# A change to a kernel

A Trainium2 kernel in raw Bass. Each change is traced through the code before it is run; then its result is given, and at the end why.

## The inputs

From the reference program:

~~~python
kernel_name = 'mk_prb_d1_jaxref_r8_7ed714'
~~~

The reference program's inputs, by name, type and shape:

~~~text
L0_attn_x: float32 [4, 512, 128]
L0_attn_nm_w1: float32 [128, 128]
L0_attn_nm_b1: float32 [128]
L0_attn_nm_w2: float32 [128, 128]
L0_attn_nm_b2: float32 [128]
L0_attn_q_w: float32 [128, 128]
L0_attn_q_b: float32 [128]
L0_attn_k_w: float32 [128, 128]
L0_attn_k_b: float32 [128]
L0_attn_v_w: float32 [128, 128]
L0_attn_v_b: float32 [128]
L0_ffn_gamma: float32 [128]
L0_ffn_beta: float32 [128]
L0_ffn_Wr: float32 [128, 8]
L0_ffn_br: float32 [8]
L0_ffn_W1: float32 [8, 128, 512]
L0_ffn_b1: float32 [8, 512]
L0_ffn_W2: float32 [8, 512, 128]
L0_ffn_b2: float32 [8, 128]
~~~

## The kernel

This version passes the check below. Parts that the changes do not touch are left out, as marked.

~~~python
import concourse.bass as bass
from concourse import mybir
from contextlib import ExitStack
def build(nc, x, nm_w1, nm_b1, nm_w2, nm_b2, q_w, q_b, k_w, k_b, v_w, v_b,
          gamma, beta, Wr, br, W1, b1, W2, b2, out):
    f32 = mybir.dt.float32
    i32 = mybir.dt.int32
    u32 = mybir.dt.uint32
    bf16 = mybir.dt.bfloat16
    f16 = mybir.dt.float16
    ALU = mybir.AluOpType
    ACT = mybir.ActivationFunctionType
    AX = mybir.AxisListType.X
    P = 128
    B, S, H = x.shape
    E, _, F = W1.shape
    K = 2
    N = B * S
    TB = S // P
    NT = N // P
    TK = NT * K
    FC = F // P
    HALF = 32
    WIN = P + 2 * HALF
    CH = WIN - P
    PADK = (TB + 1) * P
    EPS = 1e-5
    SCALE = float(H) ** -0.5
    NEG = -1e30
    ROW = H + 2
    G0, GD = H, H + 1
    NW = N * K // P
    NP = NW + E - 1
# ... lines 34 to 39 stand in the diff
    UG = 8
    CFIRST = 8
# ... lines 42 to 51 left out
    with ctx:
        def sb(name, shape, dt=f32):
            return ctx.enter_context(nc.sbuf_tensor(name, shape, dt))
        def sem(name):
            return ctx.enter_context(nc.semaphore(name))
        ident = sb("ident", [P, P])
# ... lines 58 to 65 stand in the diff
        iota_p = sb("iota_p", [P, 1])
        told_v = sb("told_v", [P, TK], f16)
        iota_s = sb("iota_s", [P, P, UG], f16)
        iota_j = sb("iota_j", [P, NP])
        iota_l = sb("iota_l", [P, NP])
# ... lines 71 to 73 left out
        w2_sb = sb("w2_sb", [H, H])
        wkqv = sb("wkqv", [H, 3, H])
        w2T = sb("w2T", [H, H])
# ... lines 77 to 85 stand in the diff
        cols = sb("cols", [P, NR])
        brows = sb("brows", [E * FC, P])
# ... lines 88 to 94 left out
        x_sb = sb("x_sb", [P, NT, H])
        xn = sb("xn", [P, NT, H])
        zrow = sb("zrow", [P, NT, ROW])
# ... lines 98 to 105 stand in the diff
        scaled = sb("scaled", [P, NT, E])
        lg = sb("lg", [P, NT, E])
# ... lines 108 to 126 left out
        didx = sb("didx", [P, NW], i32)
        gidx = sb("gidx", [P, NW], i32)
        kth = sb("kth", [P, NW], i32)
        kthf = sb("kthf", [P, NW])
        didxp = sb("didxp", [P, WP])
# ... lines 132 to 160 left out
        xnT = tmp[:, 0:B * S].rearrange("p (b s) -> p b s", b=B)
# ... lines 162 to 174 left out
        bank = [ctx.enter_context(nc.psum_tensor(f"bank{i}", [P, 512], f32)) for i in range(8)]
        def tiles(i):
            return bank[i][:, :].rearrange("p (t c) -> p t c", t=TB)
# ... lines 178 to 187 stand in the diff
        told_ps = bank[4][:, 0:NW]
        bias_ps = bank[4][:, NW:NW + FC * NP].rearrange("p (c j) -> p c j", c=FC)
# ... lines 190 to 197 stand in the diff
        yk_in = [sem(f"yk_in{b}") for b in range(B)]
        w1c_in = [sem(f"w1c_in{i}") for i in range(4)]
        (gb_in, wr_in, br_in, rows_in, brows_in, b1e_in, b2_in, w1_in, w2_in, wkqv_in, vb_in, W2_in, z_out,
# ... lines 201 to 220 stand in the diff
            return slice(TB * b, TB * b + TB)
# ... lines 222 to 228 left out
        def _(sp):
# ... lines 230 to 259 left out
            for i, ts in enumerate(PARTS):
                sp.wait_ge(out_ok, i + 1)
                sp.dma_start(ot[:, ts, :], acc[:, ts, :]).then_inc(stored, 16)
            sp.wait_ge(stored, 16 * len(PARTS))
        @block.gpsimd
# ... lines 265 to 325 stand in the diff
                g.indirect_dma_start(ysel[:, :], bass.IndirectOffsetOnAxis(ap=pidx[:, j:j + 1], axis=0),
                                     ys[:, j, :], None, bounds_check=K * N - 1, oob_is_err=False).then_inc(y_out, 16)
        @block.vector
        def _(dve):
# ... lines 330 to 343 left out
            def norm_stats(b):
# ... lines 345 to 347 left out
                last.then_inc(stat, 1)
                dve.wait_ge(stat, 2 * b + 1)
                for t in range(TB * b, TB * b + TB):
# ... lines 351 to 395 stand in the diff
            last.then_inc(best_ok, 1)
            dve.wait_ge(best_ok, 1)
            v_.tensor_tensor(rel[:, :, :], best[:, :, :], best[:, :, 0:1].to_broadcast([P, NT, E]),
# ... lines 399 to 413 left out
            v_.tensor_reduce(esum[:, :], erel[:, :, :], AX, ALU.add).then_inc(esum_ok, 1)
            dve.wait_ge(esum_ok, 1)
            v_.reciprocal(zrow[:, :, G0], esum[:, :]).then_inc(esum_ok, 1)
# ... lines 417 to 425 stand in the diff
                ins.then_inc(place_step, 1)
                dve.wait_ge(place_step, steps[0])
# ... lines 428 to 438 left out
            then(v_.tensor_scalar(pos_r[:, :], pos[:, :], P - 1, None, ALU.bitwise_and))
            with nc.allow_low_precision("whole numbers below 128 are exact in float16"):
                v_.tensor_copy(wf[:, :], pos_w[:, :])
# ... lines 442 to 447 stand in the diff
                v_.tensor_tensor(told[:, :, :, :], in_win[:, :, :, :],
                                 told_v[:, :].rearrange("p (g u) -> p g u", u=UG).unsqueeze(2).to_broadcast(wide),
                                 ALU.mult).then_inc(told_ok, 1)
# ... lines 451 to 454 left out
            def maxima(b):
                for h in range(2):
                    dve.wait_ge(s_t, 2 * b + h + 1)
                    v_.tensor_reduce(nmax[:, b % 2, 2 * h:2 * h + 2], s_ps[b % 2][h][:, :, 0:WIN], AX, ALU.max,
# ... lines 459 to 466 stand in the diff
                v_.reciprocal(pinv[:, b % 2, :], psums[:, b % 2, :]).then_inc(pinv_ok, 1)
            def attended(b):
                dve.wait_ge(base_ok, 2 * b + 2)
                dve.wait_ge(pinv_ok, b + 1)
                dve.wait_ge(pv_t, b + 1)
                for i in range(TB):
# ... lines 473 to 517 stand in the diff
                                     count[:, 0:E - 1].unsqueeze(1).to_broadcast([P, NP, E - 1]), ALU.mult).then_inc(rows_step, 1)
                elif step == 1:
# ... lines 520 to 539 left out
                elif step == 7:
                    dve.wait_ge(rows_step, 7)
                    v_.tensor_reduce(seld[:, :], sel[:, :, :].rearrange("p e j -> p j e"), AX, ALU.add)
                    v_.tensor_tensor(under[:, :], under[:, :], over[:, :], ALU.add).then_inc(rows_step, 1)
                elif step == 8:
# ... lines 545 to 550 stand in the diff
                    dve.wait_ge(y_t, j - 3)
                for c in range(FC - 1):
                    last = v_.tensor_scalar(hT[:, j % 4, c, :], h_ps[j % 3][:, c, :], minb[:, c, j:j + 1],
                                            nmaxb[:, c, j:j + 1], ALU.add, ALU.max)
                last.then_inc(hT_ok, 1)
# ... lines 556 to 563 left out
            def constant_step(i):
# ... lines 565 to 569 left out
                else:
                    dve.wait_ge(csum_ok, i)
# ... lines 572 to 579 stand in the diff
                    relu_step(j + 2)
# ... lines 581 to 586 stand in the diff
                if j == CSTEPS + 2:
# ... lines 588 to 594 stand in the diff
                                                ALU.add).then_inc(c_ok, 1)
            dve.wait_ge(c_ok, NT)
# ... lines 597 to 602 left out
        def _(act):
            a_ = nc.scalar
            for i, src in enumerate((gamma, beta)):
                act.dma_start(rows[i:i + 1, :], src.unsqueeze(0)).then_inc(gb_in, 16)
            act.dma_start(wr_sb[:, :], Wr).then_inc(wr_in, 16)
# ... lines 608 to 626 stand in the diff
            def keys(b):
                act.wait_ge(k_t, b + 1)
                a_.activation(kT[:, b, HALF:HALF + S], k_ps[:, :], ACT.Identity, bias=kqb[:, 0:1]).then_inc(k_ok, 1)
            def queries(b):
                act.wait_ge(q_t, b + 1)
                a_.activation(qT[:, b, :], q_ps[:, :], ACT.Identity, bias=qbs[:, 0:1], scale=SCALE).then_inc(q_ok, 1)
            act.wait_ge(cols_t, 1)
            a_.activation(cols[:, 0:2], cols_ps[:, 0:2], ACT.Copy).then_inc(cols_ok, 1)
# ... lines 635 to 681 stand in the diff
                    for i in (2 * h, 2 * h + 1):
                        last = a_.activation(prob[:, b % 2, i, :], s_ps[b % 2][h][:, i % 2, 0:WIN], ACT.Exp,
                                             bias=nmax[:, b % 2, i:i + 1], accum_out=psums[:, b % 2, i:i + 1])
                    last.then_inc(prob_ok, 1)
            def probs_turned(b):
                act.wait_ge(pT_t, b + 1)
                a_.activation(pTa[:, :, :], pTa_ps, ACT.Copy).then_inc(pTa_ok, 1)
            def window_turned(w):
                act.wait_ge(win_t, w + 1)
                a_.activation(xgT[:, w, :], win_ps, ACT.Identity,
                              bias=cols[:, BE:BE + 1], scale=cols[:, GA:GA + 1]).then_inc(xgT_ok, 1)
            def relu_last(j):
# ... lines 694 to 697 left out
                act.wait_ge(g_ok, j + 1)
                a_.activation(hT[:, j % 4, FC - 1, :], hT[:, j % 4, FC - 1, :], ACT.Identity,
# ... lines 700 to 721 stand in the diff
                    known.update(zip(range(j, NP), experts_of(j, min(GR, NP - j), mybir.EngineType.Activation)))
                if j + LEAD < NW:
# ... lines 724 to 728 left out
                a_.activation(ys[:, j, :], y_ps[j % 2], ACT.Copy,
                              scale=gatep[:, bass.ds(j + E - 1 - known[j], 1)]).then_inc(ys_ok, 1)
# ... lines 731 to 733 left out
                              yt[:, TB * b + TB // 2:TB * b + TB, :, :]).then_inc(yk_in[b], 16)
# ... lines 735 to 762 stand in the diff
                pe.wait_ge(k_ok, b) if b >= 1 else pe.wait_ge(fold_ok, 1)
                t_.matmul(k_ps[:, :], fold[:, 0, :], h1T[:, b, HALF:HALF + S], start=True, stop=True).then_inc(k_t, 1)
            def queries(b):
                pe.wait_ge(q_ok, b) if b >= 1 else pe.wait_ge(rb1_ok, 1)
                t_.matmul(q_ps[:, :], fold[:, 1, :], h1T[:, b, HALF:HALF + S], start=True, stop=True).then_inc(q_t, 1)
            def values(b):
# ... lines 769 to 776 stand in the diff
                    if i == TB - 1:
                        last.then_inc(v_t, 1)
                if b == B - 1:
                    last.then_inc(v4_t, 1)
# ... lines 781 to 786 stand in the diff
                                     mask[:, i:i + 1, :].to_broadcast([P, NT - i, E]),
                                     start=False, stop=i == NT - 1, skip_group_check=True)
                last.then_inc(rank_t, 1)
# ... lines 790 to 797 left out
            def scores(b):
                if b == 0:
                    pe.wait_ge(fold_ok, 1)
                    pe.wait_ge(vb_ok, 1)
# ... lines 802 to 807 stand in the diff
                pe.wait_ge(q_ok, b + 1)
                for h in range(2):
                    for i in (2 * h, 2 * h + 1):
                        t_.matmul(s_ps[b % 2][h][:, i % 2, 0:WIN], qT[:, b, i * P:(i + 1) * P],
                                  kT[:, b, i * P:i * P + WIN], start=True, stop=False)
                        last = t_.matmul(s_ps[b % 2][h][:, i % 2, 0:WIN], identb[:, :], band[:, i, :], start=False, stop=True)
                    last.then_inc(s_t, 1)
            def turn_probs(b):
                pe.wait_ge(prob_ok, 2 * b + 2)
                if b >= 1:
# ... lines 818 to 824 stand in the diff
                    last = t_.transpose(pTb_ps[0:CH, i, :], prob[:, b % 2, i, P:WIN], ident[:, :])
                last.then_inc(pT_t, 1)
            def attend(b):
                pe.wait_ge(pTa_ok, b + 1)
# ... lines 829 to 834 stand in the diff
                last.then_inc(pv_t, 1)
            def pair_biases():
                pe.wait_ge(oh8_ok, 1)
                pe.wait_ge(b1e_in, 16)
                for c in range(FC):
                    last = t_.matmul(bias_ps[:, c, :], b1e[:, c * P:(c + 1) * P], oh8[:, :], start=True, stop=True)
                last.then_inc(bias_t, 1)
            def turn_window(w):
# ... lines 843 to 918 stand in the diff
                    known.update(zip(range(j, NP), experts_of(j, min(GR, NP - j), mybir.EngineType.PE)))
# ... lines 920 to 931 left out
            def second(j):
# ... lines 933 to 936 left out
                for c in range(FC):
                    last = t_.matmul(y_ps[j % 2], hT[:, j % 4, c, :],
                                     W2s[:, bass.ds(known[j], 1), c, :].rearrange("p o h -> p (o h)"),
# ... lines 940 to 950 stand in the diff
                if j + LEAD < NW:
                    turn_window(j + LEAD)
# ... lines 953 to 980 left out
~~~

## The check

Each version is built for the chip and then run in the instruction-level simulator with its race detector on. The run must end, and the outputs must be finite and agree with the reference within bounds. A version can fail by a data race, a semaphore race, a deadlock, NaN or inf, wrong values, a read of memory that it has not written, or a refusal by the build. The simulator fills memory that was never written with NaN and refuses most reads of bytes that still belong to an earlier tile.

## Change 1, to the kernel above

~~~diff
--- before.py
+++ after.py
@@ -34,6 +34,7 @@
     WP = NP + E - 1
     NOWHERE = float(1 << 20)
     WARMUP = 26
+    WARMER = 26
     MID = N * K // 2
     LEAD = 4
     GR = 8
@@ -58,8 +59,7 @@
         upper = sb("upper", [P, P], bf16)
         ones = sb("ones", [P, P], bf16)
         ones_f = sb("ones_f", [P, P])
-        expo = sb("expo", [P, 2, TB])
-        center = sb("center", [P, P])
+        expo = sb("expo", [P, NT])
         identb = sb("identb", [P, P], bf16)
         band = sb("band", [P, TB, WIN], bf16)
         iota_e = sb("iota_e", [P, E])
@@ -77,9 +77,9 @@
         fold = sb("fold", [H, 3, H])
         wr_sb = sb("wr_sb", [H, E])
         wg = sb("wg", [H, E])
-        wgc = sb("wgc", [H, E])
         br_bc = sb("br_bc", [P, E])
         vb_bc = sb("vb_bc", [P, H])
+        vb_sb = sb("vb_sb", [P, H])
         NR = 6
         GA, BE, NB1, NB2, QB, KB = range(NR)
         rows = sb("rows", [NR, H])
@@ -98,8 +98,10 @@
         acc = sb("acc", [P, NT, H])
         stats = sb("stats", [P, NT, 6])
         mv = sb("mv", [P, NT, 2])
-        var2 = sb("var2", [P, B, 2, TB])
-        root = sb("root", [P, B, 2, TB])
+        var = sb("var", [P, NT])
+        root = sb("root", [P, NT])
+        var2 = sb("var2", [P, NT])
+        root2 = sb("root2", [P, NT])
         nmr = sb("nmr", [P, NT])
         sdev = sb("sdev", [P, NT])
         r2 = sb("r2", [P, NT])
@@ -178,10 +180,10 @@
         cols_ps, brow_ps = bank[5][:, 0:NR], bank[5][:, 0:E * FC]
         w2T_ps = bank[7][:, 0:H]
         fold_ps = bank[0][:, 0:3 * H].rearrange("p (a c) -> p a c", a=3)
-        wgc_ps, sums_ps = bank[1][:, 0:E], bank[1][:, E:2 * E]
+        sums_ps = bank[4][:, NT * E:NT * E + E]
         kqb_ps, vb_ps = bank[1][:, 2 * E:2 * E + 2], bank[1][:, H:2 * H]
-        x_ps = [tiles(i) for i in (3, 2)]
-        xT_ps, h1_ps, k_ps, q_ps = tiles(3), bank[2], bank[7], bank[5]
+        xT_ps = [tiles(i) for i in (3, 6)]
+        h1_ps, k_ps, q_ps = bank[2], bank[7], bank[5]
         v_ps, v4_ps = [tiles(i) for i in (6, 5)], tiles(7)
         logit_ps = bank[4][:, 0:NT * E].rearrange("p (t e) -> p t e", e=E)
         rank_ps = bank[6][:, 0:(NT + 1) * E].rearrange("p (t e) -> p t e", e=E)
@@ -190,8 +192,8 @@
         s_ps = [[bank[i][:, :].rearrange("p (t c) -> p t c", t=2) for i in two] for two in ((0, 1), (2, 3))]
         pTa_ps, pTb_ps, pv_ps = tiles(7), tiles(6), tiles(5)
         h_ps = [tiles(i) for i in (0, 1, 2)]
-        last_ps = [bank[i][:, 0:P] for i in (6, 7)]
-        y_ps = [bank[i][:, 0:H] for i in (3, 5)]
+        last_ps = [bank[i][:, 0:P] for i in (3, 7)]
+        y_ps = [bank[i][:, 0:H] for i in (6, 5)]
         win_ps, c_ps = bank[4][:, 0:P], bank[4][:, P:P + H]
         x_in = [sem(f"x_in{b}") for b in range(B)]
         xg_in = [sem(f"xg_in{i}") for i in range(NW)]
@@ -201,20 +203,20 @@
          y_out, stored,
          ) = [sem(n) for n in (
              "gb_in wr_in br_in rows_in brows_in b1e_in b2_in w1_in w2_in wkqv_in vb_in W2_in z_out y_out stored ").split()]
-        (ident_ok, const_step, consts, iotas, zeros_ok, warm_ok, stat, xn_dve, rows_step, var_ok, root_ok, post, r2_ok, xn_act, z_ok,
-         cols_t, cols_ok, wg_ok, wgc_t, wgc_ok, w2T_t, w2T_ok, brb_ok, fold_t, fold_ok, kqb_t, kqb_ok, vb_ok,
-         brow_t, rb1_ok, x_t, xT_ok, xn_t, xnT_ok, logit_t, scaled_ok, lg_ok, best_ok, idx_ok, rel_ok, erel_ok,
+        (ident_ok, const_step, consts, iotas, slots_ok, zeros_ok, warm_ok, stat, xn_dve, rows_step, var_ok, root_ok, post, r2_ok, xn_act, z_ok,
+         cols_t, cols_ok, wg_ok, w2T_t, w2T_ok, brb_ok, fold_t, fold_ok, kqb_t, kqb_ok, vb_ok,
+         brow_t, rb1_ok, xn_t, xnT_act, xnT_dve, logit_t, scaled_ok, lg_ok, best_ok, idx_ok, rel_ok, erel_ok,
          esum_ok, gate_ok, onehot, mask_ok, rank_t, place_step, told_ok, in_slot_ok, told_t, gidx_ok, ej_ok,
-         oh8_ok, pidx_ok, bias_t, bias_ok, h1_t, h1_ok, k_t, k_ok, q_t, q_ok, v_t, v_ok, v4_t, v4_ok, s_t,
+         oh8_ok, pidx_ok, bias_t, bias_ok, h1_t, h1_ok, k_t, k_ok, q_t, q_ok, v_t, v_dve, v_act, v4_t, v4_ok, s_t,
          nmax_ok, prob_ok, pT_t, pTa_ok, pTb_ok, pinv_ok, pv_t, base_ok, acc_ok, win_t, xgT_ok, gatep_ok, h_t,
-         hT_ok, g_ok, hl_ok, y_t, ys_ok, csum_ok, c_t, c_ok, ctot_ok, sum_ok, out_ok,
+         hT_ok, g_ok, hl_ok, y_t, ys_ok, csum_ok, c_t, c_ok, ctot_ok, vbb_ok, vadd_ok, sum_ok, out_ok,
          ) = [sem(n) for n in (
-             "ident_ok const_step consts iotas zeros_ok warm_ok stat xn_dve rows_step var_ok root_ok post r2_ok xn_act z_ok cols_t "
-             "cols_ok wg_ok wgc_t wgc_ok w2T_t w2T_ok brb_ok fold_t fold_ok kqb_t kqb_ok vb_ok brow_t rb1_ok x_t "
-             "xT_ok xn_t xnT_ok logit_t scaled_ok lg_ok best_ok idx_ok rel_ok erel_ok esum_ok gate_ok onehot "
+             "ident_ok const_step consts iotas slots_ok zeros_ok warm_ok stat xn_dve rows_step var_ok root_ok post r2_ok xn_act z_ok cols_t "
+             "cols_ok wg_ok w2T_t w2T_ok brb_ok fold_t fold_ok kqb_t kqb_ok vb_ok brow_t rb1_ok "
+             "xn_t xnT_act xnT_dve logit_t scaled_ok lg_ok best_ok idx_ok rel_ok erel_ok esum_ok gate_ok onehot "
              "mask_ok rank_t place_step told_ok in_slot_ok told_t gidx_ok ej_ok oh8_ok pidx_ok bias_t bias_ok h1_t "
-             "h1_ok k_t k_ok q_t q_ok v_t v_ok v4_t v4_ok s_t nmax_ok prob_ok pT_t pTa_ok pTb_ok pinv_ok pv_t "
-             "base_ok acc_ok win_t xgT_ok gatep_ok h_t hT_ok g_ok hl_ok y_t ys_ok csum_ok c_t c_ok ctot_ok sum_ok "
+             "h1_ok k_t k_ok q_t q_ok v_t v_dve v_act v4_t v4_ok s_t nmax_ok prob_ok pT_t pTa_ok pTb_ok pinv_ok pv_t "
+             "base_ok acc_ok win_t xgT_ok gatep_ok h_t hT_ok g_ok hl_ok y_t ys_ok csum_ok c_t c_ok ctot_ok vbb_ok vadd_ok sum_ok "
              "out_ok ").split()]
         block = ctx.enter_context(nc.Block())
         def of(b):
@@ -265,61 +267,68 @@
         def _(pool):
             g = nc.gpsimd
             g.memset(ident[:, :], 0.0)
-            g.memset(expo[:, :, :], -0.5).then_inc(const_step, 1)
+            g.memset(expo[:, :], -0.5).then_inc(const_step, 1)
             pool.wait_ge(const_step, 1)
             g.affine_select(out=ident[:, :], in_=ident[:, :], compare_op=ALU.not_equal, fill=1.0,
-                            base=0, pattern=[[-1, P]], channel_multiplier=1).then_inc(ident_ok, 1)
-            g.memset(center[:, :], -1.0 / P).then_inc(const_step, 1)
-            pool.wait_ge(const_step, 2)
-            g.affine_select(out=center[:, :], in_=center[:, :], compare_op=ALU.not_equal, fill=1.0 - 1.0 / P,
                             base=0, pattern=[[-1, P]], channel_multiplier=1).then_inc(ident_ok, 1)
             def numbers(to, pattern, per_row=0, base=0):
                 return g.iota(to, pattern=pattern, base=base, channel_multiplier=per_row,
                               allow_small_or_imprecise_dtypes=True)
+            g.memset(upper[:, :], 0.0).then_inc(const_step, 1)
+            g.memset(identb[:, :], 0.0).then_inc(const_step, 1)
             g.memset(band[:, :, :], 0.0).then_inc(const_step, 1)
+            pool.wait_ge(const_step, 2)
+            g.affine_select(out=upper[:, :], in_=upper[:, :], compare_op=ALU.is_ge, fill=1.0,
+                            base=0, pattern=[[-1, P]], channel_multiplier=1)
+            pool.wait_ge(const_step, 3)
+            g.affine_select(out=identb[:, :], in_=identb[:, :], compare_op=ALU.not_equal, fill=1.0,
+                            base=0, pattern=[[-1, P]], channel_multiplier=1).then_inc(consts, 1)
             numbers(iota_e[:, :], [[1, E]])
             numbers(iota_p[:, :], [[0, 1]], 1)
-            numbers(told_v[:, :], [[1, TK]], TK, -MID)
-            numbers(iota_s[:, :, :], [[1, P], [0, UG]]).then_inc(iotas, 1)
+            numbers(told_v[:, :], [[1, TK]], TK, -MID).then_inc(iotas, 1)
             def roots(b):
                 pool.wait_ge(var_ok, b + 1)
-                g.tensor_tensor(root[:, b, :, :], var2[:, b, :, :], expo[:, :, :], ALU.pow).then_inc(root_ok, 1)
+                g.tensor_tensor(root[:, of(b)], var[:, of(b)], expo[:, of(b)], ALU.pow).then_inc(root_ok, 1)
+            def reach(step):
+                if step == 0:
+                    pool.wait_ge(const_step, 4)
+                    g.affine_select(out=band[:, :, :], in_=band[:, :, :], compare_op=ALU.is_ge, fill=NEG,
+                                    base=0, pattern=[[0, TB], [1, WIN]], channel_multiplier=-1).then_inc(const_step, 1)
+                elif step == 1:
+                    pool.wait_ge(const_step, 5)
+                    g.affine_select(out=band[:, :, :], in_=band[:, :, :], compare_op=ALU.is_ge, fill=NEG,
+                                    base=2 * HALF, pattern=[[0, TB], [-1, WIN]], channel_multiplier=1).then_inc(const_step, 1)
+                else:
+                    pool.wait_ge(const_step, 6)
+                    g.memset(band[:, 0, 0:HALF], NEG)
+                    g.memset(band[:, TB - 1, HALF + P:WIN], NEG).then_inc(consts, 1)
+            reach(0)
             roots(0)
-            g.memset(upper[:, :], 0.0).then_inc(const_step, 1)
             roots(1)
-            pool.wait_ge(const_step, 4)
-            g.affine_select(out=upper[:, :], in_=upper[:, :], compare_op=ALU.is_ge, fill=1.0,
-                            base=0, pattern=[[-1, P]], channel_multiplier=1).then_inc(consts, 1)
             roots(2)
             roots(3)
+            pool.wait_ge(var_ok, B + 1)
+            g.tensor_tensor(root2[:, :], var2[:, :], expo[:, :], ALU.pow).then_inc(root_ok, 1)
+            reach(1)
+            reach(2)
+            numbers(iota_s[:, :, :], [[1, P], [0, UG]]).then_inc(slots_ok, 1)
+            numbers(iota_j[:, :], [[1, NP]])
+            numbers(iota_l[:, :], [[P, NP]], 1).then_inc(iotas, 1)
+            pool.wait_ge(r2_ok, 1)
+            pool.wait_ge(xn_act, 2)
+            pool.wait_ge(xn_dve, 2)
             for b in range(B):
-                pool.wait_ge(xn_dve, b) if b in (1, 2) else pool.wait_ge(xn_act, b // 2 + 1)
-                pool.wait_ge(r2_ok, b + 1)
                 for t in range(TB * b, TB * b + TB):
                     last = g.tensor_tensor(zrow[:, t, 0:H], xn[:, t, :], r2[:, t:t + 1].to_broadcast([P, H]), ALU.mult)
                 last.then_inc(z_ok, 1)
-            numbers(iota_j[:, :], [[1, NP]])
-            numbers(iota_l[:, :], [[P, NP]], 1)
-            g.memset(identb[:, :], 0.0).then_inc(const_step, 1)
-            pool.wait_ge(const_step, 5)
-            g.affine_select(out=identb[:, :], in_=identb[:, :], compare_op=ALU.not_equal, fill=1.0,
-                            base=0, pattern=[[-1, P]], channel_multiplier=1)
-            g.affine_select(out=band[:, :, :], in_=band[:, :, :], compare_op=ALU.is_ge, fill=NEG,
-                            base=0, pattern=[[0, TB], [1, WIN]], channel_multiplier=-1).then_inc(const_step, 1)
-            pool.wait_ge(const_step, 6)
-            g.affine_select(out=band[:, :, :], in_=band[:, :, :], compare_op=ALU.is_ge, fill=NEG,
-                            base=2 * HALF, pattern=[[0, TB], [-1, WIN]], channel_multiplier=1).then_inc(const_step, 1)
-            pool.wait_ge(const_step, 7)
-            g.memset(band[:, 0, 0:HALF], NEG)
-            g.memset(band[:, TB - 1, HALF + P:WIN], NEG).then_inc(consts, 1)
+            for i in range(2 * B):
+                ts = slice(TB // 2 * i, TB // 2 * i + TB // 2)
+                g.tensor_tensor(acc[:, ts, :], x_sb[:, ts, :], xn[:, ts, :], ALU.add).then_inc(base_ok, 1)
             pool.wait_ge(z_out, 16)
             pool.wait_ge(gidx_ok, 1)
             for i in range(NW):
                 g.indirect_dma_start(xg[:, i, :], None, zd[:, :],
                                      bass.IndirectOffsetOnAxis(ap=gidx[:, i:i + 1], axis=0)).then_inc(xg_in[i], 16)
-                if i < 2 * B:
-                    ts = slice(TB // 2 * i, TB // 2 * i + TB // 2)
-                    g.tensor_tensor(acc[:, ts, :], x_sb[:, ts, :], xn[:, ts, :], ALU.add).then_inc(base_ok, 1)
             pool.wait_ge(pidx_ok, 1)
             for j in range(NP):
                 pool.wait_ge(ys_ok, j + 1)
@@ -351,45 +360,45 @@
                     last = v_.bn_aggr(mv[:, t, :], stats[:, t, :])
                 last.then_inc(stat, 1)
                 dve.wait_ge(stat, 2 * b + 2)
-                v_.tensor_scalar(var2[:, b, 0, :], mv[:, of(b), 1], EPS, None, ALU.add)
-                v_.tensor_scalar(var2[:, b, 1, :], mv[:, of(b), 1], 1.0 + EPS, EPS * EPS, ALU.mult,
-                                 ALU.add).then_inc(var_ok, 1)
-            def norm_scales(b):
+                v_.tensor_scalar(var[:, of(b)], mv[:, of(b), 1], EPS, None, ALU.add).then_inc(var_ok, 1)
+            def center_scaled(b):
                 dve.wait_ge(root_ok, b + 1)
-                v_.scalar_tensor_tensor(nmr[:, of(b)], mv[:, of(b), 0], -1.0, root[:, b, 0, :], ALU.mult,
+                v_.scalar_tensor_tensor(nmr[:, of(b)], mv[:, of(b), 0], -1.0, root[:, of(b)], ALU.mult,
                                         ALU.mult).then_inc(post, 1)
-                v_.tensor_tensor(sdev[:, of(b)], var2[:, b, 0, :], root[:, b, 0, :], ALU.mult).then_inc(post, 1)
-                dve.wait_ge(post, 2 * b + 2)
-                v_.tensor_tensor(r2[:, of(b)], sdev[:, of(b)], root[:, b, 1, :], ALU.mult).then_inc(r2_ok, 1)
             def normed(b):
                 dve.wait_ge(root_ok, b + 1)
-                for i in range(TB):
-                    t = TB * b + i
-                    last = v_.tensor_scalar(xn[:, t, :], x_sb[:, t, :], mv[:, t, 0:1], root[:, b, 0, i:i + 1],
+                for t in range(TB * b, TB * b + TB):
+                    last = v_.tensor_scalar(xn[:, t, :], x_sb[:, t, :], mv[:, t, 0:1], root[:, t:t + 1],
                                             ALU.subtract, ALU.mult)
                 last.then_inc(xn_dve, 1)
+            def xn_turned(b):
+                dve.wait_ge(xn_t, b + 1)
+                v_.tensor_copy(xnT[:, b, :], xT_ps[b % 2].rearrange("p t c -> p (t c)")).then_inc(xnT_dve, 1)
             norm_stats(0)
             norm_stats(1)
-            norm_scales(0)
+            center_scaled(0)
             norm_stats(2)
-            norm_scales(1)
+            center_scaled(1)
             norm_stats(3)
-            norm_scales(2)
-            normed(1)
+            v_.tensor_scalar(var2[:, :], mv[:, :, 1], 1.0 + EPS, EPS * EPS, ALU.mult, ALU.add).then_inc(var_ok, 1)
             normed(2)
-            dve.wait_ge(root_ok, B)
+            normed(3)
+            v_.tensor_tensor(sdev[:, :], var[:, :], root[:, :], ALU.mult).then_inc(post, 1)
+            xn_turned(2)
+            dve.wait_ge(root_ok, B + 1)
+            dve.wait_ge(post, 3)
+            v_.tensor_tensor(r2[:, :], sdev[:, :], root2[:, :], ALU.mult).then_inc(r2_ok, 1)
+            xn_turned(3)
             dve.wait_ge(logit_t, 1)
             dve.wait_ge(br_in, 16)
-            dve.wait_ge(wgc_ok, 1)
             v_.tensor_tensor(br_bc[:, :], br_bc[:, :], sums_ps, ALU.add).then_inc(brb_ok, 1)
-            v_.tensor_tensor(scaled[:, :, :].rearrange("p (b t) e -> p b t e", b=B),
-                             logit_ps.rearrange("p (b t) e -> p b t e", b=B),
-                             root[:, :, 1, :].unsqueeze(3).to_broadcast([P, B, TB, E]), ALU.mult).then_inc(scaled_ok, 1)
+            dve.wait_ge(r2_ok, 1)
+            v_.tensor_tensor(scaled[:, :, :], logit_ps, r2[:, :].unsqueeze(2).to_broadcast([P, NT, E]),
+                             ALU.mult).then_inc(scaled_ok, 1)
             dve.wait_ge(brb_ok, 1)
             dve.wait_ge(scaled_ok, 1)
             v_.tensor_tensor(lg[:, :, :], scaled[:, :, :], br_bc[:, :].unsqueeze(1).to_broadcast([P, NT, E]),
                              ALU.add).then_inc(lg_ok, 1)
-            norm_scales(3)
             dve.wait_ge(lg_ok, 1)
             for t in range(NT):
                 last = v_.max(best[:, t, :], lg[:, t, :])
@@ -417,9 +426,6 @@
             dve.wait_ge(esum_ok, 2)
             v_.scalar_tensor_tensor(zrow[:, :, GD], erel[:, :, 1], -1.0, zrow[:, :, G0], ALU.add, ALU.mult)
             v_.scalar_tensor_tensor(gsum[:, :], erel[:, :, 1], 1.0, zrow[:, :, G0], ALU.add, ALU.mult).then_inc(gate_ok, 1)
-            dve.wait_ge(vb_in, 16)
-            dve.wait_ge(kqb_ok, 1)
-            v_.tensor_tensor(vb_bc[:, :], vb_bc[:, :], vb_ps, ALU.add).then_inc(vb_ok, 1)
             steps = [0]
             def then(ins):
                 steps[0] += 1
@@ -442,6 +448,7 @@
                 then(v_.tensor_copy(rf[:, :], pos_r[:, :]))
             with nc.allow_low_precision("whole numbers up to 2048 are exact in float16"):
                 wide = [P, TK // UG, NW, UG]
+                dve.wait_ge(slots_ok, 1)
                 then(v_.tensor_tensor(in_win[:, :, :, :], iota_s[:, 0:NW, :].unsqueeze(1).to_broadcast(wide),
                                       wf[:, :].rearrange("p (g u) -> p g u", u=UG).unsqueeze(2).to_broadcast(wide),
                                       ALU.is_equal))
@@ -459,8 +466,7 @@
                                      negate=True).then_inc(nmax_ok, 1)
             def take_values(b):
                 dve.wait_ge(v_t, b + 1)
-                v_.tensor_tensor(v[:, b, 0:TB, :], v_ps[b % 2], vb_bc[:, :].unsqueeze(1).to_broadcast([P, TB, H]),
-                                 ALU.add).then_inc(v_ok, 1)
+                v_.tensor_copy(v[:, b, 0:TB, :], v_ps[b % 2]).then_inc(v_dve, 1)
             def probs_turned(b):
                 dve.wait_ge(pT_t, b + 1)
                 v_.tensor_copy(pTb[0:CH, :, :], pTb_ps[0:CH, :, :]).then_inc(pTb_ok, 1)
@@ -473,45 +479,39 @@
                     last = v_.scalar_tensor_tensor(acc[:, TB * b + i, :], pv_ps[:, i, :], pinv[:, b % 2, i:i + 1],
                                                    acc[:, TB * b + i, :], ALU.mult, ALU.add)
                 last.then_inc(acc_ok, 1)
-            maxima(0)
-            dve.wait_ge(told_t, 1)
-            then(v_.tensor_scalar(didx[:, :], told_ps, float(MID), None, ALU.add))
-            v_.tensor_scalar(gidx[:, :], didx[:, :], 1, None, ALU.logical_shift_right).then_inc(gidx_ok, 1)
-            dve.wait_ge(vb_ok, 1)
-            take_values(0)
-            v_.tensor_copy(didxp[:, E - 1:E - 1 + NW], didx[:, :])
-            then(v_.tensor_scalar(kth[:, :], didx[:, :], 1, None, ALU.bitwise_and))
-            v_.tensor_copy(kthf[:, :], kth[:, :])
-            take_values(1)
-            maxima(1)
-            take_values(2)
             then(v_.tensor_copy(start_i[:, :], start[:, :]))
             then(v_.tensor_scalar(start_w[:, :], start_i[:, :], 7, None, ALU.logical_shift_right))
-            take_values(3)
             then(v_.tensor_tensor(first_j[:, :], start_w[:, :], iota_e[:, :], ALU.add))
-            dve.wait_ge(v4_t, 1)
-            v_.tensor_tensor(v[:, :, TB, :], v4_ps, vb_bc[:, :].unsqueeze(1).to_broadcast([P, B, H]),
-                             ALU.add).then_inc(v4_ok, 1)
-            dve.wait_ge(consts, 2)
+            dve.wait_ge(iotas, 2)
             then(v_.tensor_tensor(past[:, :, :], iota_j[:, :].unsqueeze(2).to_broadcast([P, NP, E - 1]),
                                   first_j[:, 1:E].unsqueeze(1).to_broadcast([P, NP, E - 1]), ALU.is_ge))
             then(v_.tensor_reduce(ej[:, :], past[:, :, :], AX, ALU.add))
             v_.scalar_tensor_tensor(ej_i[:, 0:NP], iota_j[0:1, :], float(1 - NW), ej[0:1, :], ALU.add,
                                     ALU.max).then_inc(ej_ok, 1)
             v_.tensor_scalar(oh8[:, :], ej[0:E, :], iota_p[0:E, 0:1], None, ALU.is_equal).then_inc(oh8_ok, 1)
+            maxima(0)
+            maxima(1)
+            dve.wait_ge(told_t, 1)
+            then(v_.tensor_scalar(didx[:, :], told_ps, float(MID), None, ALU.add))
+            v_.tensor_scalar(gidx[:, :], didx[:, :], 1, None, ALU.logical_shift_right).then_inc(gidx_ok, 1)
+            v_.tensor_copy(didxp[:, E - 1:E - 1 + NW], didx[:, :])
+            then(v_.tensor_scalar(kth[:, :], didx[:, :], 1, None, ALU.bitwise_and))
+            v_.tensor_copy(kthf[:, :], kth[:, :])
+            take_values(0)
+            take_values(2)
+            dve.wait_ge(v4_t, 1)
+            v_.tensor_copy(v[:, :, TB, :], v4_ps).then_inc(v4_ok, 1)
+            maxima(2)
             probs_turned(0)
-            maxima(2)
+            maxima(3)
+            attended(0)
+            probs_turned(1)
             dve.wait_ge(bias_t, 1)
             v_.tensor_scalar(minb[:, :, :], bias_ps[:, 0:FC - 1, :], 0.0, None, ALU.min)
             v_.tensor_copy(lastb[:, :], bias_ps[:, FC - 1, :])
             v_.tensor_scalar(nmaxb[:, :, :], bias_ps, 0.0, -1.0, ALU.max, ALU.mult).then_inc(bias_ok, 1)
-            attended(0)
-            probs_turned(1)
-            maxima(3)
             attended(1)
             probs_turned(2)
-            attended(2)
-            probs_turned(3)
             def pair_rows(step):
                 if step == 0:
                     v_.tensor_tensor(pastn[:, :, :], past[:, :, :],
@@ -545,6 +545,17 @@
                     dve.wait_ge(rows_step, 8)
                     v_.scalar_tensor_tensor(pidx[:, :], under[:, :], NOWHERE, seld[:, :], ALU.mult,
                                             ALU.add).then_inc(pidx_ok, 1)
+            def values_bias(step):
+                if step == 3:
+                    dve.wait_ge(vb_in, 16)
+                    v_.tensor_tensor(vb_bc[:, :], vb_bc[:, :], vb_sb[:, :], ALU.add).then_inc(vbb_ok, 1)
+                if step == 4:
+                    dve.wait_ge(vbb_ok, 1)
+                    dve.wait_ge(acc_ok, B)
+                if 4 <= step < 4 + B:
+                    ts = of(step - 4)
+                    v_.tensor_tensor(acc[:, ts, :], acc[:, ts, :], vb_bc[:, :].unsqueeze(1).to_broadcast([P, TB, H]),
+                                     ALU.add).then_inc(vadd_ok, 1)
             def relu_step(j):
                 dve.wait_ge(h_t, j + 1)
                 if j >= 4:
@@ -572,8 +583,10 @@
                 v_.scalar_tensor_tensor(csum[:, :], W2s[:, e, c, :], rb1[:, i:i + 1], csum[:, :], ALU.mult,
                                         ALU.add).then_inc(csum_ok, 1)
             relu_step(0)
+            attended(2)
+            probs_turned(3)
+            relu_step(1)
             attended(3)
-            relu_step(1)
             gate_step(0)
             for j in range(NP):
                 if j + 2 < NP:
@@ -581,6 +594,7 @@
                 if j % 4 == 1 and j // 4 * 4 + 4 < NW:
                     gate_step(j // 4 * 4 + 4)
                 pair_rows(j)
+                values_bias(j)
                 if CFIRST <= j < CSTEPS:
                     for i in range(E * FC * (j - CFIRST) // (CSTEPS - CFIRST), E * FC * (j - CFIRST + 1) // (CSTEPS - CFIRST)):
                         constant_step(i)
@@ -588,7 +602,7 @@
                     dve.wait_ge(c_t, 1)
                     v_.tensor_copy(c_tot[:, :], c_ps).then_inc(ctot_ok, 1)
                     dve.wait_ge(ctot_ok, 1)
-                    dve.wait_ge(acc_ok, B)
+                    dve.wait_ge(vadd_ok, B)
                 if CSTEPS + 2 <= j < CSTEPS + 2 + NT // 2:
                     for t in range(2 * (j - CSTEPS - 2), 2 * (j - CSTEPS - 1)):
                         v_.scalar_tensor_tensor(acc[:, t, :], c_tot[:, :], gsum[:, t:t + 1], acc[:, t, :], ALU.mult,
@@ -608,19 +622,15 @@
             act.dma_start(br_bc[:, :], br.partition_broadcast(P)).then_inc(br_in, 16)
             act.wait_ge(warm_ok, 1)
             a_.activation(warm[:, :], warm[:, :], ACT.Exp)
-            def x_turned(b):
-                act.wait_ge(x_t, b + 1)
-                a_.activation(xnT[:, b, :], x_ps[b % 2].rearrange("p t c -> p (t c)"), ACT.Copy).then_inc(xT_ok, 1)
             def normed(b):
-                act.wait_ge(post, 2 * b + 1)
-                for i in range(TB):
-                    t = TB * b + i
+                act.wait_ge(post, b + 1)
+                for t in range(TB * b, TB * b + TB):
                     last = a_.activation(xn[:, t, :], x_sb[:, t, :], ACT.Identity, bias=nmr[:, t:t + 1],
-                                         scale=root[:, b, 0, i:i + 1])
+                                         scale=root[:, t:t + 1])
                 last.then_inc(xn_act, 1)
             def xn_turned(b):
                 act.wait_ge(xn_t, b + 1)
-                a_.activation(xnT[:, b, :], xT_ps.rearrange("p t c -> p (t c)"), ACT.Copy).then_inc(xnT_ok, 1)
+                a_.activation(xnT[:, b, :], xT_ps[b % 2].rearrange("p t c -> p (t c)"), ACT.Copy).then_inc(xnT_act, 1)
             def hidden(b):
                 act.wait_ge(h1_t, b + 1)
                 a_.activation(h1T[:, b, HALF:HALF + S], h1_ps[:, :], ACT.Relu, bias=cols[:, NB1:NB1 + 1]).then_inc(h1_ok, 1)
@@ -635,47 +645,43 @@
             act.wait_ge(wr_in, 16)
             act.wait_ge(cols_ok, 1)
             a_.activation(wg[:, :], wr_sb[:, :], ACT.Copy, scale=cols[:, GA:GA + 1]).then_inc(wg_ok, 1)
-            x_turned(0)
-            act.wait_ge(wgc_t, 1)
-            a_.activation(wgc[:, :], wgc_ps, ACT.Copy).then_inc(wgc_ok, 1)
-            x_turned(1)
             normed(0)
-            x_turned(2)
-            x_turned(3)
-            xn_turned(0)
+            act.wait_ge(w2T_t, 1)
+            a_.activation(w2T[:, :], w2T_ps, ACT.Copy).then_inc(w2T_ok, 1)
             act.wait_ge(cols_t, 2)
             a_.activation(cols[:, 2:NR], cols_ps[:, 2:NR], ACT.Copy).then_inc(cols_ok, 1)
-            act.wait_ge(w2T_t, 1)
-            a_.activation(w2T[:, :], w2T_ps, ACT.Copy).then_inc(w2T_ok, 1)
+            xn_turned(0)
+            normed(1)
+            act.wait_ge(fold_t, 1)
+            a_.activation(fold[:, :, :], fold_ps, ACT.Copy).then_inc(fold_ok, 1)
             act.wait_ge(zeros_ok, 2)
             act.wait_ge(cols_ok, 2)
             hidden(0)
-            act.wait_ge(fold_t, 1)
-            a_.activation(fold[:, :, :], fold_ps, ACT.Copy).then_inc(fold_ok, 1)
             xn_turned(1)
             act.wait_ge(kqb_t, 1)
             a_.activation(kqb[:, 0:1], kqb_ps[:, 0:1], ACT.Identity, bias=cols[:, KB:KB + 1])
             a_.activation(kqb[:, 1:2], kqb_ps[:, 1:2], ACT.Identity, bias=cols[:, QB:QB + 1]).then_inc(kqb_ok, 1)
-            normed(3)
             act.wait_ge(kqb_ok, 1)
             a_.activation(qbs[:, :], kqb[:, 1:2], ACT.Copy, scale=SCALE).then_inc(kqb_ok, 1)
-            hidden(1)
-            xn_turned(2)
+            a_.activation(vb_sb[:, :], vb_ps, ACT.Copy).then_inc(vb_ok, 1)
             act.wait_ge(brow_t, 1)
             a_.activation(rb1[:, :], brow_ps, ACT.Relu).then_inc(rb1_ok, 1)
+            hidden(1)
             act.wait_ge(kqb_ok, 2)
             keys(0)
+            queries(0)
+            hidden(2)
+            keys(1)
+            queries(1)
             act.wait_ge(rel_ok, 1)
             a_.activation(erel[:, :, :], rel[:, :, :], ACT.Exp).then_inc(erel_ok, 1)
-            queries(0)
-            hidden(2)
-            xn_turned(3)
-            keys(1)
-            queries(1)
             hidden(3)
             for b in (2, 3):
                 keys(b)
                 queries(b)
+            def take_values(b):
+                act.wait_ge(v_t, b + 1)
+                a_.activation(v[:, b, 0:TB, :], v_ps[b % 2], ACT.Copy).then_inc(v_act, 1)
             def exps(b):
                 for h in range(2):
                     act.wait_ge(nmax_ok, 2 * b + h + 1)
@@ -700,22 +706,24 @@
                               bias=nmaxb[:, FC - 1, j:j + 1]).then_inc(hl_ok, 1)
             exps(0)
             exps(1)
+            take_values(1)
+            take_values(3)
             probs_turned(0)
             act.wait_ge(pinv_ok, 1)
             exps(2)
+            probs_turned(1)
             window_turned(0)
-            probs_turned(1)
             act.wait_ge(pinv_ok, 2)
+            exps(3)
             window_turned(1)
-            exps(3)
+            probs_turned(2)
             window_turned(2)
-            probs_turned(2)
-            window_turned(3)
-            probs_turned(3)
             known = {}
             act.wait_ge(ej_ok, 1)
             act.wait_ge(bias_ok, 1)
             relu_last(0)
+            window_turned(3)
+            probs_turned(3)
             relu_last(1)
             for j in range(NP):
                 if j % GR == 0:
@@ -735,28 +743,27 @@
         @block.tensor
         def _(pe):
             t_ = nc.tensor
-            def turn_x(b):
-                pe.wait_ge(x_in[b], 16)
+            def turned(b):
+                return (xnT_act, b + 1) if b < 2 else (xnT_dve, b - 1)
+            def turn_xn(b):
+                pe.wait_ge(xn_act, b + 1) if b < 2 else pe.wait_ge(xn_dve, b - 1)
                 if b >= 2:
-                    pe.wait_ge(xT_ok, b - 1)
+                    pe.wait_ge(xnT_act, b - 1)
                 for i in range(TB):
-                    last = t_.transpose(x_ps[b % 2][:, i, :], x_sb[:, TB * b + i, :], ident[:, :])
-                last.then_inc(x_t, 1)
+                    last = t_.transpose(xT_ps[b % 2][:, i, :], xn[:, TB * b + i, :], ident[:, :])
+                last.then_inc(xn_t, 1)
             def logits(b):
-                pe.wait_ge(xT_ok, b + 1)
+                pe.wait_ge(*turned(b))
+                if b == 0:
+                    pe.wait_ge(wg_ok, 1)
                 for i in range(TB):
-                    last = t_.matmul(logit_ps[:, TB * b + i, :], xnT[:, b, i * P:(i + 1) * P], wgc[:, :], start=True, stop=True)
+                    last = t_.matmul(logit_ps[:, TB * b + i, :], xnT[:, b, i * P:(i + 1) * P], wg[:, :], start=True, stop=True)
                 if b == B - 1:
                     last.then_inc(logit_t, 1)
-            def turn_xn(b):
-                pe.wait_ge(xn_dve, b) if b in (1, 2) else pe.wait_ge(xn_act, b // 2 + 1)
-                pe.wait_ge(xnT_ok, b) if b >= 1 else pe.wait_ge(xT_ok, B - 1)
-                for i in range(TB):
-                    last = t_.transpose(xT_ps[:, i, :], xn[:, TB * b + i, :], ident[:, :])
-                last.then_inc(xn_t, 1)
             def hidden(b):
-                pe.wait_ge(xnT_ok, b + 1)
-                pe.wait_ge(h1_ok, b) if b >= 1 else pe.wait_ge(xT_ok, B)
+                pe.wait_ge(*turned(b))
+                if b >= 1:
+                    pe.wait_ge(h1_ok, b)
                 t_.matmul(h1_ps[:, :], w1_sb[:, :], xnT[:, b, :], start=True, stop=True).then_inc(h1_t, 1)
             def keys(b):
                 pe.wait_ge(h1_ok, b + 1)
@@ -769,8 +776,10 @@
                 if b == 0:
                     pe.wait_ge(k_ok, B)
                     pe.wait_ge(q_ok, B)
-                if b >= 2:
-                    pe.wait_ge(v_ok, b - 1)
+                if b == 2:
+                    pe.wait_ge(v_dve, 1)
+                if b == 3:
+                    pe.wait_ge(v_act, 1)
                 for i in range(TB + 1):
                     last = t_.matmul(v_ps[b % 2][:, i, :] if i < TB else v4_ps[:, b, :], h1T[:, b, i * P:(i + 1) * P],
                                      fold[:, 2, :], start=True, stop=True)
@@ -781,6 +790,7 @@
             def ranks():
                 pe.wait_ge(mask_ok, 1)
                 pe.wait_ge(consts, 1)
+                pe.wait_ge(xnT_dve, 2)
                 t_.matmul(rank_ps, upper[:, :], mask[:, :, :], start=True, stop=False, skip_group_check=True)
                 for i in range(NT):
                     last = t_.matmul(rank_ps[:, i + 1:NT + 1, :], ones[:, :],
@@ -802,6 +812,7 @@
                     pe.wait_ge(consts, 2)
                 if b == 1:
                     pe.wait_ge(h1_ok, B)
+                    pe.wait_ge(xnT_dve, 1)
                 if b >= 2:
                     pe.wait_ge(prob_ok, 2 * b - 2)
                 pe.wait_ge(k_ok, b + 1)
@@ -818,7 +829,7 @@
                     pe.wait_ge(pTa_ok, b)
                     pe.wait_ge(pTb_ok, b)
                 else:
-                    pe.wait_ge(v_ok, B)
+                    pe.wait_ge(v_dve, 2)
                     pe.wait_ge(v4_ok, 1)
                 for i in range(TB):
                     t_.transpose(pTa_ps[:, i, :], prob[:, b % 2, i, 0:P], ident[:, :])
@@ -829,6 +840,8 @@
                 pe.wait_ge(pTb_ok, b + 1)
                 if b >= 1:
                     pe.wait_ge(acc_ok, b)
+                else:
+                    pe.wait_ge(v_act, 2)
                 for i in range(TB):
                     t_.matmul(pv_ps[:, i, :], pTa[:, i, :], v[:, b, i, :], start=True, stop=False)
                     last = t_.matmul(pv_ps[:, i, :], pTb[:, i, :], v[:, b, i + 1, :], start=False, stop=True)
@@ -843,76 +856,69 @@
                 pe.wait_ge(xg_in[w], 16)
                 pe.wait_ge(xgT_ok, w) if w >= 1 else pe.wait_ge(bias_ok, 1)
                 t_.transpose(win_ps, xg[:, w, 0:H], ident[:, :]).then_inc(win_t, 1)
+            def keep_warm(n):
+                for _ in range(n):
+                    t_.matmul(bank[4][:, 0:P], ones[:, :], ones[:, :], start=True, stop=True)
             pe.wait_ge(warm_ok, 2)
-            for _ in range(WARMUP):
-                t_.matmul(bank[4][:, 0:P], ones[:, :], ones[:, :], start=True, stop=True)
-            pe.wait_ge(ident_ok, 2)
+            keep_warm(WARMUP)
+            pe.wait_ge(ident_ok, 1)
             pe.wait_ge(gb_in, 32)
             t_.transpose(cols_ps[:, 0:2], rows[0:2, :], ident[0:2, 0:2]).then_inc(cols_t, 1)
-            turn_x(0)
-            turn_x(1)
+            keep_warm(WARMER)
             pe.wait_ge(wg_ok, 1)
             t_.matmul(sums_ps, cols[:, BE:BE + 1].to_broadcast([H, P]), wr_sb[:, :], start=True, stop=True)
-            t_.matmul(wgc_ps, center[:, :], wg[:, :], start=True, stop=True).then_inc(wgc_t, 1)
-            turn_x(2)
-            pe.wait_ge(wgc_ok, 1)
-            logits(0)
-            turn_x(3)
-            logits(1)
-            turn_xn(0)
-            logits(2)
-            logits(3)
+            pe.wait_ge(w2_in, 16)
+            t_.transpose(w2T_ps, w2_sb[:, :], ident[:, :]).then_inc(w2T_t, 1)
             pe.wait_ge(rows_in, 64)
             t_.transpose(cols_ps, rows[:, :], ident[0:NR, 0:NR]).then_inc(cols_t, 1)
-            pe.wait_ge(w2_in, 16)
-            t_.transpose(w2T_ps, w2_sb[:, :], ident[:, :]).then_inc(w2T_t, 1)
-            pe.wait_ge(w1_in, 16)
-            hidden(0)
+            turn_xn(0)
             pe.wait_ge(w2T_ok, 1)
             pe.wait_ge(wkqv_in, 48)
             t_.matmul(fold_ps, w2T[:, :], wkqv[:, :, :], start=True, stop=True).then_inc(fold_t, 1)
-            turn_xn(1)
             pe.wait_ge(cols_ok, 2)
-            pe.wait_ge(brb_ok, 1)
             for i in range(2):
                 t_.matmul(kqb_ps[:, i:i + 1], wkqv[:, i, :], cols[:, NB2:NB2 + 1], start=True, stop=True)
             t_.matmul(vb_ps, cols[:, NB2:NB2 + 1].to_broadcast([H, P]), wkqv[:, 2, :],
                       start=True, stop=True).then_inc(kqb_t, 1)
             pe.wait_ge(brows_in, 16)
             t_.transpose(brow_ps, brows[:, :], ident[0:E * FC, 0:E * FC]).then_inc(brow_t, 1)
+            logits(0)
+            turn_xn(1)
+            pe.wait_ge(w1_in, 16)
+            hidden(0)
+            turn_xn(2)
+            turn_xn(3)
+            logits(1)
             hidden(1)
-            turn_xn(2)
+            logits(2)
+            logits(3)
             keys(0)
             queries(0)
             hidden(2)
-            ranks()
-            turn_xn(3)
             keys(1)
             queries(1)
             hidden(3)
             keys(2)
             queries(2)
+            ranks()
             scores(0)
             keys(3)
             queries(3)
+            scores(1)
             tell_places()
-            scores(1)
             for b in range(B):
                 values(b)
-            pair_biases()
+            scores(2)
             turn_probs(0)
-            scores(2)
+            scores(3)
             attend(0)
             turn_probs(1)
+            pair_biases()
             turn_window(0)
-            scores(3)
+            attend(1)
             turn_window(1)
-            attend(1)
+            turn_probs(2)
             turn_window(2)
-            turn_probs(2)
-            attend(2)
-            turn_window(3)
-            turn_probs(3)
             known = {}
             def first(j):
                 if j % GR == 0:
@@ -940,11 +946,14 @@
                                      start=c == 0, stop=c == FC - 1)
                 last.then_inc(y_t, 1)
             pe.wait_ge(ej_ok, 1)
+            pe.wait_ge(prob_ok, 2 * B)
+            first(0)
+            attend(2)
+            turn_window(3)
+            turn_probs(3)
             pe.wait_ge(pTa_ok, B)
-            pe.wait_ge(pTb_ok, B)
-            first(0)
-            attend(B - 1)
             first(1)
+            attend(3)
             pe.wait_ge(W2_in, 16)
             pe.wait_ge(acc_ok, B)
             for j in range(NP):
~~~

### Trace

1. Hunks in order.
- Setup: WARMER; `expo`, `root`, `var`, `var2`, `root2` become [P, NT]; `center` and `wgc` go; `vb_sb` arrives.
- PSUM: `sums_ps` to bank 4, `xT_ps` in banks 3/6, `last_ps` 3/7, `y_ps` 6/5.
- Semaphores: `slots_ok`, `xnT_act`, `xnT_dve`, `v_dve`, `v_act`, `vbb_ok`, `vadd_ok` replace six others.
- Pool: constants reordered, one `root2` step, zrow and acc sums before the gathers.
- DVE: normalisation, router logits, `ej` early, value bias moved onto `acc`.
- ACT and PE: new orders; x is no longer turned.

2. Arithmetic. The old code scaled centred x·wg by ((1+EPS)var+EPS²)^-0.5. The new one uses xn·wg·r2, with r2 = `sdev`·`root2` and `sdev` = var·root, the square root of var+EPS. The product is the same. Do the padding rows of v need the bias that is no longer added? Their band entries are NEG, so their probability is zero, and normalised probabilities sum to 1, so one bias on `acc` is equal.

3. Pool counts. `const_step`: expo 1, upper 2, identb 3, band 4. Waits of 2 and 3 precede the selects; `reach(0)` waits 4 and makes 5, `reach(1)` waits 5 and makes 6, `reach(2)` waits 6. `ident_ok` reaches 1 and PE waits 1. `consts` 1 follows upper and identb, 2 follows band. `iota_s` is covered by `slots_ok`, `iota_j` by `iotas` 2. These agree.

4. DVE statistics. `sdev` reads `var`, written on the same engine, and the Trainium skill's VectorE page says the drain does not make such a read safe. `normed(3)` has waited `root_ok` 4, which follows Pool's wait on `var_ok` 4, so it is ordered. `post` is 1, 2, then 3 for `sdev`; the wait is 3. Pool's fifth root waits `var_ok` 5 and DVE waits `root_ok` 5. ACT `normed(0)`, `normed(1)` wait `post` 1, 2. Pool zrow waits `r2_ok` 1, `xn_act` 2, `xn_dve` 2.

5. Early banks.
- Bank 4: warmups, sums at columns 128:136 and logits at 0:128 are all PE. Later `start=True` writes clear bits, not data (the skill's PSUM page), so sums survive until DVE reads after `logit_t`.
- Bank 5: the second `cols_ps` transpose follows `wg_ok`, hence the first copy; brow follows `cols_ok` 2; q follows `rb1_ok`.
- Bank 3: b=0 read by ACT, b=2 waits `xnT_act` 1; scores(1) waits `xnT_dve` 1.
- Bank 6: b=3 waits `xnT_act` 2; ranks wait `xnT_dve` 2.
- Bank 1: scores(0) waits `vb_ok`, now ACT's copy, which follows both kqb reads.

6. Early order. PE w2T, cols, turn_xn(0) against ACT normed(0), w2T, cols, xn_turned(0): matches. Fold before ACT's fold wait: matches. PE hidden(0) precedes turn_xn(2), and turn_xn(3) needs only ACT xn_turned(1), which follows hidden(0). DVE xn_turned(3) precedes the wait on `logit_t`. ACT waits `rel_ok` before hidden(3); DVE gets there from logits alone. PE is already at hidden(3), which needs `h1_ok` 3 after that. No cycle.

7. Values. values(2) waits `v_dve` 1 (bank 6, DVE take 0); values(3) waits `v_act` 1 (bank 5, ACT take 1). DVE reaches take 0 after maxima(1) and `told_t`; PE issues scores(1) and tell_places before values, so these are met. turn_probs(0) waits `v_dve` 2 and `v4_ok` for banks 6 and 7. attend(0) waits `v_act` 2 for bank 5 and for the values.

8. `oh8_ok` now precedes the DVE read of `told_ps` in bank 4. Can `pair_biases` write that bank during the read? PE passes turn_probs(0) first, whose `v_dve` 2 comes after didx on DVE. Closed by that wait. turn_window(0) waits `bias_ok`.

9. Attention middle. PE: scores(2), turn_probs(0), scores(3), attend(0), turn_probs(1), biases, window 0, attend(1). scores(2) needs `prob_ok` 2, scores(3) needs 4. ACT exps(2) overwrites prob slot 0 after `pT_t` 1 and `pinv_ok` 1; exps(3) slot 1 after `pT_t` 2 and `pinv_ok` 2. DVE maxima(3), attended(0), probs_turned(1), biases follow the same sequence. Window 0 waits for DVE's biases, whose predecessors PE has already issued. `pTa` is rewritten only after `pT_t` b+1, which PE issues behind attend(b-1). Holds.

10. Tail. PE: `prob_ok` 8, first(0) into banks 0 and 3 (scores read); attend(2); window 3; turn_probs(3); `pTa_ok` 4; first(1) into banks 1 and 7; attend(3). ACT: relu_last(0), window 3, probs_turned(3), relu_last(1). DVE: relu_step(0), attended(2), probs_turned(3), relu_step(1), attended(3). attend(3) needs `pTb_ok` 4 and `acc_ok` 3, both ahead. `y_ps` bank 6 is free by `pTb_ok` 4, bank 5 by `acc_ok` 4. The expected cross waits all resolve.

11. `vb_sb`. DVE reads it in step 3 with no wait on `vb_ok`. PE waited `vb_ok` in scores(0), then raised `s_t`, which DVE waited in maxima(0); ordered. Step 4 waits `vbb_ok` and `acc_ok` 4; steps 4 to 7 raise `vadd_ok` to 4, and the c_tot use waits for B. Pool's acc writes are ordered by `base_ok`.

12. Operands. Each DVE instruction has one PSUM input, Pool none. Space growth is a few dozen bytes: `vb_sb` replaces `center`. Semaphore names and strings line up.

13. `past` is now written before `told_t`. Views of `tmp` are among left-out lines, so whether `past` shares bytes with `told` cannot be decided. `xnT` is safe: `past` follows `rank_t`, and ranks now follow hidden(3) on PE. `kthf` has no increment of its own, but the wait on `bias_t` lies behind `v_dve` 2.

14. No fault is established. The riskiest new access is the bias matmul into bank 4 after the early `oh8_ok`, closed by `pe.wait_ge(v_dve, 2)`; next is the unseen aliasing. The forecast is a pass.

Verdict before the run: it passes the check (chance of passing: 81 in 100).

### Result

The version passed the check. It also gave the right result on a Trainium2 chip.

## Why change 1 passed

A near version failed with a data race:

~~~text
RaceCondition: Single-core race (core 0)
READ(var2) without proper synchronization with prior op WRITE(var2) which is DVE instruction #52, but this READ is only synchronized with DVE instructions through #51.
Prior Instruction I-798 : DVE TensorScalarPtr out=[dt.float32@var2_set:[[16, 128], [1, 16]]] in=[dt.float32@mv_set+1:[[32, 128], [2, 16]], 1.00001, 0.00000000010000000000000002] op0=AluOpType.mult reverse0=False op1=AluOpType.add reverse1=False apply_transpose=False is_tensor_scalar_addr=False is_scalar_tensor_tensor=False is_tensor_tensor_scan=False negate_second_output=False  update:S[var_ok]++1
[cut]
~~~

From that version to this one (the hunks that bear on the fault; 7 others are left out):

~~~diff
--- before.py
+++ after.py
@@ -308,4 +308,5 @@
             roots(2)
             roots(3)
+            pool.wait_ge(var_ok, B + 1)
             g.tensor_tensor(root2[:, :], var2[:, :], expo[:, :], ALU.pow).then_inc(root_ok, 1)
             reach(1)
~~~

The place that could most easily break is Pool's new fifth power: `g.tensor_tensor(root2[:, :], var2[:, :], expo[:, :], ALU.pow)`. DVE writes `var2` in an instruction of its own after `norm_stats(3)`, and that write raises `var_ok` to 5. `roots(3)` has waited only for 4, so it covers the DVE instructions up to the last `var` write and not the next one.

The line `pool.wait_ge(var_ok, B + 1)`, with B = 4, closes this. Every raise of `var_ok` comes from the one DVE queue, so the value 5 means that the `var2` write has completed.

The near version lacked exactly that wait. Its message fits: the read of `var2` was synchronized only through DVE instruction #51, while the writer is #52, the TensorScalarPtr with 1.00001 that updates `var_ok`. On a chip, Pool could then raise old or partly written values to the power. That failing version was not run on a chip. The rule that a read on another engine needs synchronization covering its writer comes from the message, and the skill's architecture page says that engines synchronize only through semaphores.

Downstream, `root_ok` 5 gates the DVE read of `root2`, and `r2_ok` gates Pool's read of `r2`.

The trace in hindsight. Step 4 decided it: "Pool's fifth root waits `var_ok` 5". Step 14 ranks the bias matmul as riskiest, though the near run broke at step 4's place.

Step 6: "`turn_xn(3)` needs only ACT xn_turned(1)" is false; it also waits `xn_dve` 2. "needs `h1_ok` 3 after that" is false; ACT's `hidden(2)` gives 3 before the `rel_ok` wait. "DVE gets there from logits alone" is false too: before `rel` DVE also waits `root_ok` 5 from Pool and `br_in`.

Step 12: "growth is a few dozen bytes" is false. `expo` adds 32, `vb_sb` 512; `center` frees 512, `wgc` 32; the var and root tiles stay at 64 floats. The net is 0.

Step 13 rests on left-out lines for the `tmp` views and for "`past` follows `rank_t`". The pass shows no harmful overlap in the simulated run.

To carry over. When a per-batch producer gains one more write on the same semaphore, recount it and check that the consumer on the other engine waits for the new total, not the total of the last batch.
